# A change to a kernel

A Trainium2 kernel in raw Bass. Each change is traced through the code before it is run; then its result is given, and at the end why.

## The inputs

The reference program's inputs, by name, type and shape:

~~~text
x: float32 [3125, 64]
src: int32 [53125]
dst: int32 [53125]
edge_type_8: int32 [53125]
edge_weight: float32 [53125]
L0_gnn_weight_r: float32 [8, 64, 64]
L1_gnn_W_attn: float32 [64, 128]
L1_gnn_b_attn: float32 [64]
L1_gnn_w_out: float32 [64]
L2_gnn_Wxz: float32 [3, 64, 64]
L2_gnn_bxz: float32 [64]
L2_gnn_Whz: float32 [3, 64, 64]
L2_gnn_bhz: float32 [64]
L2_gnn_Wxr: float32 [3, 64, 64]
L2_gnn_bxr: float32 [64]
L2_gnn_Whr: float32 [3, 64, 64]
L2_gnn_bhr: float32 [64]
L2_gnn_Wxh: float32 [3, 64, 64]
L2_gnn_bxh: float32 [64]
L2_gnn_Whh: float32 [3, 64, 64]
L2_gnn_bhh: float32 [64]
L3_gnn_weight: float32 [64, 64]
L3_gnn_bias: float32 [64]
~~~

## The kernel

This version passes the check below. Parts that the changes do not touch are left out, as marked.

~~~python
from contextlib import ExitStack
import concourse.bass as bass
from concourse import mybir
from concourse.alu_op_type import AluOpType as ALU
F32, I32, BF16, I16 = mybir.dt.float32, mybir.dt.int32, mybir.dt.bfloat16, mybir.dt.int16
ACT = mybir.ActivationFunctionType
AX = mybir.AxisListType
PE_ENGINE = mybir.EngineType.PE
def gnn_kernel(nc, ins, out):
    P = 128
    N, D = ins["x"].shape
    E = ins["src"].shape[0]
    R = ins["L0_gnn_weight_r"].shape[0]
    NB = -(-N // P)
    NFULL = N // P
    NREST = N - NFULL * P
    T = -(-E // P)
    H = 8
    IT = T // (2 * H)
    assert IT * 2 * H == T and N < NB * P
    TC = -(-T // P)
    TL = T - (TC - 1) * P
# ... lines 23 to 31 stand in the diff
    CELLS = NODES * EXT
    DUMP = CELLS + (1 << 14)
    PAIRS = DUMP + T * P
    ZERO_STEPS = NB
    VB = N // P
# ... lines 37 to 42 left out
    MAIN = VB * P // BANK
# ... lines 44 to 46 left out
    GT = 4
    NG = -(-NB // GT)
# ... lines 49 to 57 left out
    with ctx:
        def sb(name, shape, dt=F32):
            return ctx.enter_context(nc.sbuf_tensor(name, shape, dt))
        def ps(name, shape, dt=F32):
            return ctx.enter_context(nc.psum_tensor(name, shape, dt))
        def sem(name):
            return ctx.enter_context(nc.semaphore(name))
        relation_rows = nc.dram_tensor("relation_rows", [NB * P, R * D], F32).ap()
        attention_rows = nc.dram_tensor("attention_rows", [NB * P, 2 * D], F32).ap()
# ... lines 67 to 70 left out
        def carve(mem, at, shape, dt=F32):
            n = 1
            for x in shape:
                n *= x
            words = n // 2 if dt in (BF16, I16) else n
            view = mem[:, at:at + words]
            view = view if dt == F32 else view.bitcast(dt)
# ... lines 78 to 84 stand in the diff
        tile_block, at = carve(big, at, [T])
        tile_ends, at = carve(big, at, [2, T])
        raw_dst, at = carve(big, at, [TC, P], I32)
        raw_src, at = carve(big, at, [TC, P], I32)
        raw_type, at = carve(big, at, [TC, P], I32)
        raw_weight, at = carve(big, at, [TC, P])
        src_hi_i, at = carve(big, at, [TC, P], I32)
        src_lo_i, at = carve(big, at, [TC, P], I32)
# ... lines 93 to 95 left out
        for _ in range(6):
# ... lines 97 to 99 left out
        local_bf, at = carve(big, at, [TC, P], BF16)
        idx_rel, at = carve(big, at, [T], I32)
        col_hi, at = carve(big, at, [T])
        col_lo, at = carve(big, at, [T])
        col_key, at = carve(big, at, [T])
        dump_at, at = carve(big, at, [T])
        dup_right, at = carve(big, at, [T, 7], BF16)
        degree_parts = dup_right[:, :, 0:3]
        w_rel, at = carve(big, at, [R, D])
        assert at <= T * D
        key_ring, eq = [], []
        at = 0
        for h in range(2):
            view, at = carve(big, at, [H * P])
            key_ring.append(view)
            view, at = carve(big, at, [H, P], BF16)
            eq.append(view)
        dup_seen, at = carve(big, at, [T + 2 * H, 4])
# ... lines 118 to 126 stand in the diff
        carried, at = carve(big, at, [EB - VB, NODES], BF16)
        Tx1, at = carve(big, at, [NB, D])
        assert at <= end
        support, at = carve(big, end, [EB, D])
        assert at <= T * D
        idx_src = sb("idx_src", [P, T], I32)
        col_local = sb("col_local", [P, T])
# ... lines 134 to 139 left out
        weight_e = score
# ... lines 141 to 160 left out
        dup_mask = sb("dup_mask", [P, 4])
# ... lines 162 to 165 left out
        ident = sb("ident", [P, P])
# ... lines 167 to 173 stand in the diff
        w_attn = sb("w_attn", [D, 2 * D])
        w_attn_t = sb("w_attn_t", [D, 2, D])
        b_attn = sb("b_attn", [P, D])
# ... lines 177 to 183 left out
        X = sb("X", [P, NB, D])
        Hn = sb("Hn", [P, NB, D])
        stat = [sb(f"stat{i}", [P, NB, 1]) for i in range(6)]
# ... lines 187 to 190 left out
        stage_mem = sb("stage_mem", [P, NB * 2 * D])
        stage = stage_mem[:, :].rearrange("p (b c) -> p b c", b=NB)
        xc, at = carve(stage_mem, 0, [NB, D])
        sq, _ = carve(stage_mem, at, [NB, D])
        shifted, at = carve(stage_mem, 0, [T])
        shift, at = carve(stage_mem, at, [T])
# ... lines 197 to 236 stand in the diff
        h_stack, at = carve(rings, at, [NODES])
        ext_t, _ = carve(rings, at, [BANK])
        ext_rest, at = carve(rings, at + BANK, [EB - VB, D])
# ... lines 240 to 254 stand in the diff
        raw_loaded = sem("raw_loaded")
# ... lines 256 to 274 left out
        mm_taken = [sem(f"mm_taken{k}") for k in range(4)]
        table_staged = sem("table_staged")
        passes = ["rel", "att"]
        table_stored = {k: sem(f"table_stored_{k}") for k in [*passes, "gcn"]}
        idx_copied = {k: sem(f"idx_copied_{k}") for k in passes}
        gathered = {k: [sem(f"gathered_{k}{h}") for h in range(2)] for k in passes}
        FREED = 2 * IT + 2
# ... lines 282 to 299 stand in the diff
        cells_turned = sem("cells_turned")
# ... lines 301 to 315 left out
        Tx1_ready = sem("Tx1_ready")
# ... lines 317 to 328 stand in the diff
        edge_vals_ready = sem("edge_vals_ready")
# ... lines 330 to 337 left out
        gates_done = sem("gates_done")
# ... lines 339 to 345 stand in the diff
        def nodes_of(i):
            if i == MAIN:
# ... lines 348 to 502 left out
        def _(pool):
# ... lines 504 to 516 left out
            pool.memset(zeros[:, :], 0.0).then_inc(consts_ready, 1)
            pool.iota(ext_col[:, :, 0], [[P, TC]], base=N - 1, channel_multiplier=1,
                      allow_small_or_imprecise_dtypes=True).then_inc(consts_ready, 1)
            pool.iota(lane_i[:, :], [[0, 4]], base=0, channel_multiplier=1).then_inc(consts_ready, 1)
            pool.iota(group_at[:, :], [[1, 4]], base=0, channel_multiplier=0).then_inc(consts_ready, 1)
            pool.iota(dump_at, [[P, T]], base=DUMP, channel_multiplier=1,
                      allow_small_or_imprecise_dtypes=True).then_inc(consts_ready, 1)
# ... lines 524 to 542 stand in the diff
                            ).then_inc(gathered[key][h], 16)
            def scatter(first, end):
                for t in range(first, end):
                    done = scattered[t // H % 2]
                    if t % H == 0 and t >= 2 * H:
                        pool.wait_ge(done, 16 * H * (t // (2 * H)))
# ... lines 549 to 561 stand in the diff
            pool.iota(node_at[:, VB * P:NODES], [[1, NODES - VB * P]], base=VB * P, channel_multiplier=0
                      ).then_inc(node_at_ready, 1)
            pool.wait_ge(table_stored["gcn"], 16)
# ... lines 565 to 569 left out
        def _(act):
            def std(k):
                act.wait_ge(var_ready, k + 1)
                act.activation(stat[3][:, :, :], stat[2][:, :, :], ACT.Sqrt).then_inc(std_ready, 1)
            def take_turned(s, to):
                for g in range(NG):
# ... lines 576 to 578 left out
                    act.activation(to[:, g * GT * P:g * GT * P + w], work[n % 2][0:D, 0:w], ACT.Copy
# ... lines 580 to 607 stand in the diff
                               banks[MAIN].rearrange("p (q b c) -> p q b c", q=QUADS, c=32), ACT.Copy).then_inc(ext_t_ready, 1)
            def take_extra(n, half):
                for g in range(NG):
                    w = min(GT, NB - g * GT) * P
                    act.wait_ge(extra_done, n + g + 1)
                    act.activation(h_stack[half * D:(half + 1) * D, g * GT * P:g * GT * P + w],
                                   work[3][half * D:(half + 1) * D, 0:w], ACT.Copy).then_inc(extra_taken, 1)
            def take_banks(k):
                for i in range(0, MAIN + 1, 2):
                    act.wait_ge(sums_done, k * (MAIN - 1) + (i + 1 if i < MAIN else 1))
                    act.activation(nodes_of(i), bank_cells(i), ACT.Copy).then_inc(bank_by_act, 1)
            std(0)
            for g in range(-(-PAIRED // GT)):
                w = min(GT, PAIRED - g * GT) * P
                act.wait_ge(pair_turned, g + 1)
                act.activation(hT_pair[:, g * GT * P:g * GT * P + w], work[g % 2][:, 0:w], ACT.Copy).then_inc(pair_taken, 1)
            for b in range(NB):
# ... lines 625 to 636 stand in the diff
            def attention_step(it, last):
                for h in range(2):
                    act.wait_ge(gathered["att"][h], (it + 1) * (16 * H))
                    if not last:
                        copy_indices(idx_src, it + 1, h, idx_copied["att"])
                    act.activation(edge_rows[:, bass.ds(it * (2 * H) + h * H, H), 0:D], rows2[h][:, :, D:2 * D],
                                   ACT.Copy).then_inc(rows_kept, 1)
                    act.wait_ge(bank_read, it * 2 + h + 3)
                    act.activation(msg[h][:, :, :], msg[h][:, :, :], ACT.Tanh).then_inc(tanh_ready, 1)
            with act.Fori(0, IT - 1) as it:
                attention_step(it, False)
# ... lines 648 to 654 stand in the diff
            take_banks(0)
# ... lines 656 to 668 left out
        def _(pe):
# ... lines 670 to 679 left out
            def clear(bank):
# ... lines 681 to 717 stand in the diff
                              ).then_inc(slot_free[key], 1)
                with pe.Fori(0, IT) as it:
                    for h in range(2):
                        _, at = nc.values_load_multi_w_load_instructions(
                            block_at[0:1, bass.ds(it * (2 * H) + h * H, H)], engines=[PE_ENGINE],
                            min_val=0, max_val=NB - 1,
                            skip_runtime_bounds_check_because="a node's block, below NB")
# ... lines 725 to 738 stand in the diff
                return pe.matmul(bank[half * D:(half + 1) * D, 0:w], rows_, cells, start=False, stop=False,
                                 skip_group_check=True)
# ... lines 741 to 846 left out
            for i in range(2):
                t = pe.transpose(work[3][0:D, i * D:(i + 1) * D], w_attn[:, i * D:(i + 1) * D], ident[0:D, 0:D])
# ... lines 849 to 859 stand in the diff
                    pe.wait_ge(mm_taken[1], g - 1)
                for b in range(g * GT, min((g + 1) * GT, NB)):
                    c = (b - g * GT) * P
# ... lines 863 to 869 stand in the diff
            for c in range(TC):
# ... lines 871 to 881 left out
            for i in range(2):
                for c in range(TC):
                    k = P if c < TC - 1 else TL
                    t = pe.matmul(work[1][0:k, i * TC + c:i * TC + c + 1], carries[0:1, i, c * P:c * P + k],
                                  ident[0:1, 0:1], start=True, stop=True)
            t.then_inc(carries_turned, 1)
# ... lines 888 to 899 stand in the diff
                turn_extra(6, Tx1, 1, 1 + NG + 1, b)
                g = b - 6 - NG
                if 0 <= g < NG:
                    pe.wait_ge(extra_taken, 1 + NG + 1 + NG + g)
                    for x in range(g * GT, min((g + 1) * GT, NB)):
                        c = (x - g * GT) * P
                        m = pe.matmul(work[3][:, c:c + 2 * D], h_stack[:, x * P:(x + 1) * P],
                                      w_stack[:, :, :].rearrange("d g f -> d (g f)"), start=True, stop=True,
                                      skip_group_check=True)
# ... lines 909 to 959 left out
        def _(dve):
            steps = [0]
            def then(ins):
                steps[0] += 1
                ins.then_inc(vec, 1)
                dve.wait_ge(vec, steps[0])
            def per_node(a):
                return a[:, :, :].to_broadcast([P, NB, D])
            def layernorm(k, sqrt_no):
# ... lines 969 to 973 left out
                dve.tensor_scalar(stat[2][:, :, :], stat[0][:, :, :], 1.0 / D, EPS, ALU.mult, ALU.add).then_inc(var_ready, 1)
                dve.wait_ge(std_ready, sqrt_no)
# ... lines 976 to 987 stand in the diff
                for w in range(2):
                    o = dve.tensor_scalar(onehot_t[h][:, w, :], local_ring[h][:, :], iota_part[:, w:w + 1], None,
# ... lines 990 to 1062 stand in the diff
                then(dve.tensor_tensor(rest, v, three[:, :, 0:1], ALU.subtract))
                then(dve.tensor_copy(three[:, :, 1:2], rest))
                then(dve.tensor_tensor(three[:, :, 2:3], rest, three[:, :, 1:2], ALU.subtract))
            def indices(key, out):
                then(dve.tensor_tensor(key_off, key, dump_at, ALU.subtract))
                then(dve.scalar_tensor_tensor(key_off, seen, 2.0, key_off, ALU.is_lt, ALU.mult))
                dve.tensor_tensor(out[:, :], key_off, dump_at, ALU.add).then_inc(idx_ready, 1)
# ... lines 1070 to 1152 left out
            dve.wait_ge(attn_w_turned, 1)
# ... lines 1154 to 1179 stand in the diff
            dve.tensor_tensor(stat[2][:, :, :], stat[0][:, :, :], stat[4][:, :, :], ALU.add).then_inc(var_ready, 1)
# ... lines 1181 to 1187 left out
            for g in range(NG):
                bs = slice(g * GT, min((g + 1) * GT, NB))
                n = bs.stop - bs.start
# ... lines 1191 to 1202 stand in the diff
            dve.sem_inc(rows_free["att"], 2)
            dve.sem_inc(bank_read, 2)
# ... lines 1205 to 1217 left out
                    dve.sem_inc(rows_free["att"], 1)
# ... lines 1219 to 1257 left out
                    then(dve.tensor_tensor(V[0:rows_, cs, e], V[0:rows_, cs, e], carry_cols[0:rows_, i, cs], ALU.max))
# ... lines 1259 to 1276 stand in the diff
            dve.tensor_tensor(T_rows, Hn[:, :, :], per_node(dis), ALU.mult).then_inc(rows_scaled, 1)
            then(dve.tensor_tensor(bias_cheb[:, :, :], b_cheb[:, 0, :, :], b_cheb[:, 1, :, :], ALU.add))
# ... lines 1279 to 1286 left out
            for g in range(NG):
                bs = slice(g * GT, min((g + 1) * GT, NB))
# ... lines 1289 to 1349 left out
    shape = inputs["x"].shape
# ... lines 1351 to 1354 left out
~~~

## The check

Each version is built for the chip and then run in the instruction-level simulator with its race detector on. The run must end, and the outputs must be finite and agree with the reference within bounds. A version can fail by a data race, a semaphore race, a deadlock, NaN or inf, wrong values, a read of memory that it has not written, or a refusal by the build. The simulator fills memory that was never written with NaN and refuses most reads of bytes that still belong to an earlier tile.

## Change 1, to the kernel above

~~~diff
--- before.py
+++ after.py
@@ -23,9 +23,8 @@
     EFULL = E // P
     EREST = E - EFULL * P
     BANK = 512
-    ACC_BANKS = -(-(NB + 1) * D // BANK)
-    COUNTS = ACC_BANKS * BANK - 4 * (NB + 1)
-    assert COUNTS >= (NB + 1) * D
+    D1 = D + 1
+    PER_BANK = BANK // D1
     EB = -(-(N + T - 1) // P)
     EXT = EB * P
     NODES = NB * P
@@ -78,7 +77,7 @@
             if len(shape) == 2:
                 view = view.rearrange("p (a b) -> p a b", a=shape[0])
             return view, at + words
-        big = sb("big", [P, T * D])
+        big = sb("big", [P, T * D1])
         edge_rows = big[:, :].rearrange("p (t c) -> p t c", t=T)
         relation_stage, at = carve(big, 0, [NB, R * D])
         hT_pair, at = carve(big, at, [PAIRED * P])
@@ -118,9 +117,7 @@
         seen, at = carve(big, at, [T])
         key_off, at = carve(big, at, [T])
         assert at <= NB * R * D
-        pd, _ = carve(big, NB * R * D, [NB, D])
-        pd_rest, _ = carve(big, NB * R * D + NB * D, [NB, D])
-        hT_att, _ = carve(big, NB * R * D + 2 * NB * D, [NODES])
+        hT_att, _ = carve(big, NB * R * D, [NODES])
         hT_att = hT_att[0:D]
         slot_mem, at = carve(big, 0, [SLOTS, SLOT])
         turned_cells, end = carve(big, at, [TURNS, SLOT])
@@ -167,7 +164,6 @@
         iota_wide, _ = carve(big, 0, [2 * P])
         iota_row = sb("iota_row", [P, NB + 1])
         iota_bf = sb("iota_bf", [P, 2 * P], BF16)
-        ones_bf = sb("ones_bf", [P, 1], BF16)
         iota_part = sb("iota_part", [P, NB])
         zeros = sb("zeros", [P, BANK], BF16)
         fold_ident = sb("fold_ident", [P, D])
@@ -197,40 +193,39 @@
         expo, at = carve(stage_mem, at, [T])
         carry_f, at = carve(stage_mem, at, [2, T])
         carry_b, at = carve(stage_mem, at, [2, T])
-        count_parts, _ = carve(stage_mem, 3 * T, [T, 3], BF16)
-        weight_rest, _ = carve(stage_mem, 5 * T, [T, 1])
         degree_rest, _ = carve(stage_mem, 0, [T, 1])
         assert at <= NB * 2 * D
         carries = sb("carries", [1, 2, T])
         carry_cols = sb("carry_cols", [P, 2, TC])
         idx_ring = [sb(f"idx_ring{h}", [P, H], I32) for h in range(2)]
-        HOT, ROW, PART = H * (P + P // 2 + 2 * NB), H * 2 * D, H * 3 * D // 2
-        RINGS = 2 * (HOT + ROW + PART + 2 * H * D)
+        HOT, ROW = H * (2 * P + P // 2 + 2 * NB), H * 2 * D
+        RINGS = 2 * (HOT + ROW + 2 * H * D)
         rings = sb("rings", [P, RINGS])
         hot_ring = [rings[:, h * HOT:(h + 1) * HOT] for h in range(2)]
         row_ring = [rings[:, 2 * HOT + h * ROW:2 * HOT + (h + 1) * ROW] for h in range(2)]
-        part_ring = [rings[:, 2 * (HOT + ROW) + h * PART:2 * (HOT + ROW) + (h + 1) * PART] for h in range(2)]
         rows2 = [carve(row_ring[h], 0, [H, 2 * D])[0] for h in range(2)]
-        rows = [carve(row_ring[h], 0, [H, D])[0] for h in range(2)]
+        rows = [rows2[h][:, :, 0:D1] for h in range(2)]
         msg = [carve(rings, RINGS - (h + 1) * H * D, [H, D])[0] for h in range(2)]
         rest = [carve(rings, RINGS - (h + 3) * H * D, [H, D])[0] for h in range(2)]
-        parts = [carve(part_ring[h], 0, [H, 3 * D], BF16)[0] for h in range(2)]
         onehot, onehot_lo, onehot_hi, hi_parts = [], [], [], []
         onehot_t, local_ring = [], []
         for h in range(2):
             at = 0
-            for kept, shape in ((onehot, [H, 2 * P]), (onehot_lo, [H, P]), (onehot_hi, [H, NB]), (hi_parts, [H, 3 * NB])):
+            view, at = carve(hot_ring[h], at, [H, 2 * P])
+            onehot.append(view)
+            for kept, shape in ((onehot_lo, [H, P]), (onehot_hi, [H, NB]), (hi_parts, [H, 3 * NB])):
                 view, at = carve(hot_ring[h], at, shape, BF16)
                 kept.append(view)
             view, at = carve(hot_ring[h], 0, [H * P], BF16)
             local_ring.append(view)
-            view, at = carve(hot_ring[h], at, [2, H * P], BF16)
+            view, at = carve(hot_ring[h], at, [2, H * P])
             onehot_t.append(view)
+            assert at <= HOT
         V, at = carve(hot_ring[0], 0, [TC, P])
         prefix, at = carve(hot_ring[0], at, [TC, P])
         suffix, at = carve(hot_ring[1], 0, [TC, P])
-        attend_mem = sb("attend_mem", [P, (NB + 1) * 3 * D // 2])
-        attend_dst, _ = carve(attend_mem, 0, [NB + 1, 3 * D], BF16)
+        attend_mem = sb("attend_mem", [P, (NB + 1) * D])
+        attend_dst, _ = carve(attend_mem, 0, [NB + 1, D])
         T_rows, _ = carve(attend_mem, 0, [NB, D])
         sums_t, at = carve(rings, 0, [NODES])
         node_at, _ = carve(rings, 0, [NODES], I16)
@@ -240,15 +235,14 @@
         ext_parts, at = carve(rings, at, [EB - VB, 3 * D], BF16)
         assert at <= RINGS
         above = sb("above", [P, 1])
-        acc = ps("acc", [P, ACC_BANKS * BANK])
-        work = [ps(f"work{i}", [P, BANK]) for i in range(4)]
-        banks = [acc[:, i * BANK:(i + 1) * BANK] for i in range(ACC_BANKS)] + [w[:, :] for w in work]
-        assert ACC_BANKS == 4 and MAIN == 6
-        def rows_in(bank):
-            return bank[:, :].rearrange("p (t d) -> p t d", t=H)
-        msg_agg = [rows_in(work[h]) for h in range(2)]
-        rest_in = {"rel": [rows_in(work[1])] * 2, "agg": [rows_in(work[2 + h]) for h in range(2)]}
-        table_banks = [*banks[0:ACC_BANKS], *banks[ACC_BANKS + 2:]]
+        acc = ps("acc", [P, 8 * BANK])
+        banks = [acc[:, i * BANK:(i + 1) * BANK] for i in range(8)]
+        work = banks[4:8]
+        assert MAIN == 6 and (NB + 1) * P <= (MAIN + 1) * BANK and (NB + 1) % GT * P + 3 * NB <= BANK
+        node_sums = acc[0:D1]
+        degree_bank, dup_bank = work[2], work[3]
+        degree_at = (NB + 1) * P - MAIN * BANK
+        table_banks = [*banks[0:4], *banks[6:8]]
         raw_cleared = sem("raw_cleared")
         x_cleared = sem("x_cleared")
         consts_ready = sem("consts_ready")
@@ -282,18 +276,18 @@
         sum_passes = ["rel", "agg"]
         slot_free = {k: sem(f"slot_free_{k}") for k in [*sum_passes, "att"]}
         onehot_ready = {k: sem(f"onehot_ready_{k}") for k in [*sum_passes, "att"]}
-        msg_ready = {k: sem(f"msg_ready_{k}") for k in sum_passes}
-        part1_ready = {k: sem(f"part1_ready_{k}") for k in sum_passes}
-        rest_ready = {k: sem(f"rest_ready_{k}") for k in sum_passes}
-        part2_ready = {k: sem(f"part2_ready_{k}") for k in sum_passes}
         rows_free = {k: sem(f"rows_free_{k}") for k in passes}
         sums_taken = {k: sem(f"sums_taken_{k}") for k in sum_passes}
+        dups_read = sem("dups_read")
+        rows_copied = sem("rows_copied")
+        sums_by_act = sem("sums_by_act")
+        sums_by_dve = sem("sums_by_dve")
+        nodes_turned = sem("nodes_turned")
         keys_stored = sem("keys_stored")
         keys_here = [sem(f"keys_here{h}") for h in range(2)]
         keys_read = sem("keys_read")
         ext_loaded = sem("ext_loaded")
         ext_cleared = sem("ext_cleared")
-        dups_taken = sem("dups_taken")
         idx_ready = sem("idx_ready")
         zeroed = sem("zeroed")
         scattered = [sem(f"scattered{h}") for h in range(2)]
@@ -317,12 +311,12 @@
         last_done = sem("last_done")
         support_here = sem("support_here")
         local_here = [sem(f"local_here{h}") for h in range(2)]
-        pd_ready = sem("pd_ready")
         bank_read = sem("bank_read")
         tanh_ready = sem("tanh_ready")
         rows_kept = sem("rows_kept")
         prod_ready = sem("prod_ready")
         hi_ready = sem("hi_ready")
+        ones_ready = sem("ones_ready")
         scores_ready = sem("scores_ready")
         shifted_ready = sem("shifted_ready")
         scores_turned = sem("scores_turned")
@@ -339,7 +333,7 @@
         vec = sem("vec")
         out_stored = sem("out_stored")
         RAW_LOADS = 4 * 3 + 5
-        CONSTS = 14
+        CONSTS = 13
         PASS_SLOTS = VSLOTS + NB
         EXT_LOADS = EB - VB + 1
         block = ctx.enter_context(nc.Block())
@@ -524,19 +518,19 @@
             pool.wait_ge(consts_ready, 8)
             pool.affine_select(out=ident[:, :], in_=ident[:, :], compare_op=ALU.not_equal, fill=1.0,
                                base=0, pattern=[[-1, P]], channel_multiplier=1).then_inc(consts_ready, 1)
-            pool.memset(ones_bf[:, :], 1.0).then_inc(consts_ready, 1)
             pool.tensor_copy(iota_row[:, :], iota_wide[:, 0:NB + 1]).then_inc(consts_ready, 1)
             pool.tensor_copy(iota_bf[:, :], iota_wide).then_inc(consts_ready, 1)
             pool.memset(attend_dst[:, NB, :], 0.0).then_inc(consts_ready, 1)
             pool.memset(same_flags[:, TC * P:TC * P + 1], 0.0).then_inc(consts_ready, 1)
-            def gather(key, table, ring, width, stores):
+            def gather(key, table, ring, width, stores, shares):
                 pool.wait_ge(table_stored[key], 16 * stores)
                 with pool.Fori(0, IT) as it:
                     for h in range(2):
-                        pool.wait_ge(rows_free[key], it * 2 + h + 1)
                         pool.wait_ge(idx_copied[key], it * 2 + h + 1)
-                        pool.nop(nofuse=True)
                         for u in range(H):
+                            if u % (H // shares) == 0:
+                                pool.wait_ge(rows_free[key], it * (2 * shares) + (h * shares + u * shares // H + 1))
+                                pool.nop(nofuse=True)
                             pool.indirect_dma_start(
                                 ring[h][:, u, 0:width], None, table,
                                 bass.IndirectOffsetOnAxis(ap=idx_ring[h][:, u:u + 1], axis=0),
@@ -549,13 +543,14 @@
                     pool.indirect_dma_start(pairs_by_src, bass.IndirectOffsetOnAxis(ap=idx_by_src[:, t:t + 1], axis=0),
                                             pair_val[:, t:t + 1], None).then_inc(done, 16)
             pair_val = dup_val[:, 2 * H:]
-            gather("rel", relation_rows.rearrange("n (r f) -> (n r) f", r=R), rows, D, 5)
+            pool.wait_ge(ones_ready, 2)
+            gather("rel", relation_rows.rearrange("n (r f) -> (n r) f", r=R), rows, D, 5, 2)
             pool.wait_ge(zeroed, 16 * ZERO_STEPS)
             pool.wait_ge(idx_ready, 1)
             scatter(0, EARLY)
-            gather("att", attention_rows, rows2, 2 * D, 1)
+            gather("att", attention_rows, rows2, 2 * D, 1, 1)
             scatter(EARLY, T)
-            pool.wait_ge(slot_free["agg"], FREED)
+            pool.wait_ge(nodes_turned, 2)
             for k in range(SPANS - 1):
                 pool.iota(node_at[:, k * SPAN_CELLS:(k + 1) * SPAN_CELLS], [[32, QUADS], [P, SPAN], [1, 32]],
                           base=k * SPAN_CELLS, channel_multiplier=0).then_inc(node_at_ready, 1)
@@ -580,28 +575,24 @@
                                    ).then_inc(turn_taken, 1)
             def copy_indices(index, it, h, sem):
                 act.activation(idx_ring[h][:, :], index[:, bass.ds(it * (2 * H) + h * H, H)], ACT.Copy).then_inc(sem, 1)
-            def split_messages(key, index=None):
-                if index is not None:
+            def feed_relations():
+                for h in range(2):
+                    copy_indices(idx_rel, 0, h, idx_copied["rel"])
+                with act.Fori(0, IT - 1) as it:
                     for h in range(2):
-                        copy_indices(index, 0, h, idx_copied[key])
-                def step(it, last):
+                        act.wait_ge(gathered["rel"][h], (it + 1) * (16 * H))
+                        copy_indices(idx_rel, it + 1, h, idx_copied["rel"])
+            def copy_rows():
+                with act.Fori(0, IT) as it:
                     for h in range(2):
-                        if key == "rel":
-                            act.wait_ge(slot_free[key], it * 2 + h + 1)
-                            source = rows[h]
-                        else:
-                            act.wait_ge(msg_ready[key], it * 2 + h + 1)
-                            source = msg_agg[h]
-                        if index is not None:
-                            act.wait_ge(gathered[key][h], (it + 1) * (16 * H))
-                            if not last:
-                                copy_indices(index, it + 1, h, idx_copied[key])
-                        act.activation(parts[h][:, :, 0:D], source[:, :, :], ACT.Copy).then_inc(part1_ready[key], 1)
-                        act.wait_ge(rest_ready[key], it * 2 + h + 1)
-                        act.activation(parts[h][:, :, D:2 * D], rest_in[key][h], ACT.Copy).then_inc(part2_ready[key], 1)
-                with act.Fori(0, IT - 1) as it:
-                    step(it, False)
-                step(IT - 1, True)
+                        act.wait_ge(slot_free["agg"], it * 2 + h + 1)
+                        act.activation(rows[h][:, :, :], edge_rows[:, bass.ds(it * (2 * H) + h * H, H), :], ACT.Copy
+                                       ).then_inc(rows_copied, 1)
+            def take_sums(key):
+                act.wait_ge(slot_free[key], FREED)
+                for i in range(0, MAIN + 1, 2):
+                    w = min(BANK, NODES - i * BANK)
+                    act.activation(sums_t[0:D1, i * BANK:i * BANK + w], banks[i][0:D1, 0:w], ACT.Copy).then_inc(sums_by_act, 1)
             def take_ext(k):
                 act.wait_ge(slot_done, k * PASS_SLOTS + VSLOTS)
                 act.activation(ext_t.rearrange("p (b q c) -> p q b c", q=QUADS, c=32),
@@ -625,12 +616,13 @@
                 act.wait_ge(mm_done[0], b + 1)
                 act.activation(relation_stage[:, b, :], table_banks[b % len(table_banks)], ACT.Copy).then_inc(mm_taken[0], 1)
             act.wait_ge(prep_taken, 1)
-            split_messages("rel", idx_rel)
+            feed_relations()
+            take_sums("rel")
             act.wait_ge(var_ready, 2)
             act.activation(stat[3][:, :, :], stat[2][:, :, :], ACT.Sqrt).then_inc(std_ready, 1)
             std(2)
             take_turned(0, hT_att)
-            act.wait_ge(pd_ready, 1)
+            act.wait_ge(mm_taken[1], NG)
             for h in range(2):
                 copy_indices(idx_src, 0, h, idx_copied["att"])
             act.wait_ge(idx_ready, 1)
@@ -648,7 +640,9 @@
             attention_step(IT - 1, True)
             act.wait_ge(expo_ready, 1)
             act.activation(weight_e[:, :], expo[:, :], ACT.Exp).then_inc(weight_ready, 1)
-            split_messages("agg")
+            act.wait_ge(ones_ready, 3)
+            copy_rows()
+            take_sums("agg")
             std(3)
             take_ext(0)
             take_extra(1, 0)
@@ -681,37 +675,47 @@
                 return pe.matmul(bank, zeros[:, 0:P], zeros[:, :], start=True, stop=False, skip_group_check=True)
             def clear_sums(key, wait=None):
                 if wait is not None:
-                    pe.wait_ge(wait, 1)
-                for i in range(ACC_BANKS):
+                    pe.wait_ge(wait, 2)
+                for i in range(MAIN + 1):
                     m = clear(banks[i])
-                    if i >= ACC_BANKS - 2:
+                    if i >= MAIN - 1:
                         m.then_inc(slot_free[key], 1)
-            def add_up(key, counted):
+            def add_up(key):
                 with pe.Fori(0, IT) as it:
                     for h in range(2):
                         _, at = nc.values_load_multi_w_load_instructions(
                             block_at[0:1, bass.ds(it * (2 * H) + h * H, H)], engines=[PE_ENGINE], min_val=0, max_val=NB - 1,
                             skip_runtime_bounds_check_because="a node's block, below NB")
-                        pe.wait_ge(onehot_ready[key], it * 2 + h + (2 if key == "rel" else 1))
+                        pe.wait_ge(onehot_ready[key], it * 2 + h + 1)
+                        if key == "rel":
+                            pe.wait_ge(gathered[key][h], (it + 1) * (16 * H))
+                        else:
+                            pe.wait_ge(rows_copied, it * 2 + h + 1)
                         for u in range(H):
-                            there = acc[:, bass.ds(at[u] * D, 2 * D)]
-                            n, what = counted(it, h * H + u)
-                            counts_there = acc[:, bass.ds(at[u] * 3 + COUNTS, 6)]
                             for w in range(2):
-                                hot = onehot[h][:, u, w * P:(w + 1) * P]
-                                for k in range(3):
-                                    m = pe.matmul(there[:, w * D:(w + 1) * D], hot,
-                                                  parts[h][:, u, k * D:(k + 1) * D],
-                                                  start=False, stop=False, skip_group_check=True)
-                                m = pe.matmul(counts_there[:, 3 * w:3 * w + n], hot, what,
+                                m = pe.matmul(node_sums[:, bass.ds(at[u] * P + w * P, P)], rows[h][:, u, :],
+                                              onehot[h][:, u, w * P:(w + 1) * P],
                                               start=False, stop=False, skip_group_check=True)
                             if key == "rel":
-                                m = pe.matmul(work[0][:, 0:3 * NB], onehot_lo[h][:, u, :], hi_parts[h][:, u, :],
-                                              start=False, stop=False, skip_group_check=True)
-                                m = pe.matmul(work[2 + h][:, u * 7:(u + 1) * 7], eq[h][:, u, :],
+                                if u % (H // 2) == H // 2 - 1:
+                                    m.then_inc(rows_free[key], 1)
+                                m = pe.matmul(degree_bank[:, degree_at:degree_at + 3 * NB], onehot_lo[h][:, u, :],
+                                              hi_parts[h][:, u, :], start=False, stop=False, skip_group_check=True)
+                        if key == "rel":
+                            pe.wait_ge(dups_read, it * 2 + h + 2)
+                            for u in range(H):
+                                m = pe.matmul(dup_bank[:, u * 7:(u + 1) * 7], eq[h][:, u, :],
                                               dup_right[:, bass.ds(it * (2 * H) + (h * H + u), 1), :]
                                               .rearrange("p a c -> p (a c)"), start=True, stop=True, skip_group_check=True)
                         m.then_inc(slot_free[key], 1)
+            def turn_nodes(k):
+                pe.wait_ge(sums_by_act, (k + 1) * (MAIN // 2 + 1))
+                pe.wait_ge(sums_by_dve, (k + 1) * (MAIN // 2))
+                for b in range(NB):
+                    c = b // PER_BANK * BANK + b % PER_BANK * D1
+                    t = pe.matmul(acc[:, c:c + D1], sums_t[0:D1, b * P:(b + 1) * P], ident[0:D1, 0:D1],
+                                  start=True, stop=True, skip_group_check=True)
+                t.then_inc(nodes_turned, 1)
             def look_up(key):
                 for h in range(2):
                     pe.matmul(work[2 + h][:, :], zeros[:, 0:P], zeros[:, :], start=True, stop=True
@@ -725,14 +729,10 @@
                         pe.wait_ge(onehot_ready[key], it * 2 + h + 1)
                         pe.wait_ge(bank_read, it * 2 + h + 1)
                         for u in range(H):
-                            there = (attend_dst[:, :, :].rearrange("p b c -> p (b c)")
-                                     [:, bass.ds(at[u] * (3 * D), 6 * D)])
+                            there = (attend_dst[:, :, :].rearrange("p b c -> p (b c)")[:, bass.ds(at[u] * D, 2 * D)])
                             for w in range(2):
-                                for part in range(3):
-                                    m = pe.matmul(work[2 + h][:, u * D:(u + 1) * D],
-                                                  onehot_t[h][:, w, u * P:(u + 1) * P],
-                                                  there[:, (3 * w + part) * D:(3 * w + part + 1) * D],
-                                                  start=(w == 0 and part == 0), stop=False, skip_group_check=True)
+                                m = pe.matmul(work[2 + h][:, u * D:(u + 1) * D], onehot_t[h][:, w, u * P:(u + 1) * P],
+                                              there[:, w * D:(w + 1) * D], start=(w == 0), stop=False, skip_group_check=True)
                         m.then_inc(slot_free[key], 1)
             def rows_times(bank, half, rows_, cells):
                 w = cells.shape[-1]
@@ -849,11 +849,11 @@
             t.then_inc(attn_w_turned, 1)
             pe.wait_ge(tile_info_ready, 1)
             pe.wait_ge(attn_w_taken, 1)
-            pe.matmul(work[0][:, 0:3 * NB], zeros[:, 0:P], zeros[:, 0:3 * NB], start=True, stop=False, skip_group_check=True)
             clear_sums("rel")
-            add_up("rel", counted=lambda it, u: (1, ones_bf[:, :]))
+            add_up("rel")
+            turn_nodes(0)
             turn(0, Hn, 2)
-            pe.wait_ge(dups_taken, 2)
+            pe.wait_ge(dups_read, 2 * IT + 2)
             for g in range(NG):
                 pe.wait_ge(turn_taken, g + 1)
                 if g >= 2:
@@ -863,7 +863,6 @@
                     m = pe.matmul(work[2 + g % 2][:, c:c + 2 * D], hT_att[:, b * P:(b + 1) * P],
                                   w_attn_t[:, :, :].rearrange("d a j -> d (a j)"), start=True, stop=True)
                 m.then_inc(mm_done[1], 1)
-            pe.wait_ge(pd_ready, 1)
             pe.wait_ge(mm_taken[1], NG)
             look_up("att")
             pe.wait_ge(shifted_ready, 1)
@@ -888,12 +887,12 @@
             pe.wait_ge(max_ready, 1)
             for c in range(TC):
                 k = P if c < TC - 1 else TL
-                t = pe.transpose(work[2][:, c * P:c * P + k], prefix[0:k, c, :], ident[0:k, 0:k])
+                t = pe.transpose(work[3][:, c * P:c * P + k], prefix[0:k, c, :], ident[0:k, 0:k])
             t.then_inc(max_turned, 1)
             clear_sums("agg", sums_taken["rel"])
-            add_up("agg", counted=lambda it, u: (3, count_parts[:, bass.ds(it * (2 * H) + u, 1), :]
-                                                 .rearrange("p a c -> p (a c)")))
-            pe.wait_ge(sums_taken["agg"], 1)
+            add_up("agg")
+            turn_nodes(1)
+            pe.wait_ge(sums_taken["agg"], 2)
             propagate(0, lambda b: turn_extra(6, Hn, 0, 1, b))
             turn_sums(0)
             def second_extra(b):
@@ -976,12 +975,6 @@
                 then(dve.reciprocal(stat[4][:, :, :], stat[3][:, :, :]))
                 then(dve.tensor_tensor(sq[:, :, :], xc[:, :, :], per_node(stat[4]), ALU.mult))
                 dve.tensor_single_scalar(Hn[:, :, :], sq[:, :, :], 0.0, ALU.max).then_inc(h_ready, 1)
-            def split():
-                part = [attend_dst[:, 0:NB, k * D:(k + 1) * D] for k in range(3)]
-                then(dve.tensor_copy(part[0], pd))
-                then(dve.tensor_tensor(pd_rest, pd, part[0], ALU.subtract))
-                then(dve.tensor_copy(part[1], pd_rest))
-                dve.tensor_tensor(part[2], pd_rest, part[1], ALU.subtract).then_inc(pd_ready, 1)
             def onehot_rows(key, here, it, h):
                 dve.wait_ge(here[h], (it + 1) * 16)
                 dve.wait_ge(slot_free[key], it * 2 + h + 1)
@@ -990,73 +983,74 @@
                                           ALU.is_equal)
                 o.then_inc(onehot_ready[key], 1)
             def take_dups(it, h):
-                got = work[2 + h][:, 0:7 * H].rearrange("p (u k) -> p u k", k=7)
+                got = dup_bank[:, 0:7 * H].rearrange("p (u k) -> p u k", k=7)
                 cols = bass.ds(it * (2 * H) + h * H, H)
                 dve.tensor_reduce(dup_val[:, cols], got[:, :, 0:3], AX.X, ALU.add)
                 return dve.tensor_tensor(dup_seen[:, cols, :], got[:, :, 3:7],
-                                         dup_mask[:, :].unsqueeze(1).to_broadcast([P, H, 4]), ALU.mult)
-            def split_rest(key, it, h, source):
-                dve.wait_ge(part1_ready[key], it * 2 + h + 1)
-                if key == "rel":
-                    dve.wait_ge(onehot_ready[key], it * 2 + h + 1)
-                return dve.tensor_tensor(rest_in[key][h], source[:, :, :], parts[h][:, :, 0:D], ALU.subtract
-                                         ).then_inc(rest_ready[key], 1)
-            def split_last(key, it, h):
-                dve.wait_ge(part2_ready[key], it * 2 + h + 1)
-                return dve.tensor_tensor(parts[h][:, :, 2 * D:3 * D], rest_in[key][h], parts[h][:, :, D:2 * D],
-                                         ALU.subtract)
-            def make_messages(key, weight):
-                if key == "rel":
-                    dve.sem_inc(rows_free[key], 2)
-                    dve.sem_inc(keys_read, 2)
-                    dve.sem_inc(onehot_ready[key], 1)
+                                         dup_mask[:, :].unsqueeze(1).to_broadcast([P, H, 4]), ALU.mult
+                                         ).then_inc(dups_read, 1)
+            def relation_hots():
+                dve.sem_inc(rows_free["rel"], 4)
+                dve.sem_inc(keys_read, 2)
+                dve.wait_ge(table_stored["rel"], 16 * 5)
                 with dve.Fori(0, IT) as it:
                     for h in range(2):
                         cols = bass.ds(it * (2 * H) + h * H, H)
-                        dve.wait_ge(slot_free[key], it * 2 + h + 1)
-                        if key == "rel":
-                            dve.wait_ge(gathered[key][h], (it + 1) * (16 * H))
-                            take_dups(it, h)
-                            source = rows[h]
-                        else:
-                            source = msg_agg[h]
-                            dve.tensor_tensor(msg_agg[h], edge_rows[:, cols, :],
-                                              weight[:, cols].unsqueeze(2).to_broadcast([P, H, D]), ALU.mult
-                                              ).then_inc(msg_ready[key], 1)
-                        if key == "rel":
-                            dve.tensor_tensor(onehot_hi[h][:, :, :],
-                                              iota_row[:, 0:NB].unsqueeze(1).to_broadcast([P, H, NB]),
-                                              col_hi[:, cols].unsqueeze(2).to_broadcast([P, H, NB]),
-                                              ALU.is_equal).then_inc(hi_ready, 1)
+                        dve.wait_ge(slot_free["rel"], it * 2 + h + 1)
+                        take_dups(it, h)
+                        dve.tensor_tensor(onehot_hi[h][:, :, :],
+                                          iota_row[:, 0:NB].unsqueeze(1).to_broadcast([P, H, NB]),
+                                          col_hi[:, cols].unsqueeze(2).to_broadcast([P, H, NB]),
+                                          ALU.is_equal).then_inc(hi_ready, 1)
+                        dve.wait_ge(keys_here[h], (it + 1) * 16)
+                        for u in range(H):
+                            col = bass.ds(it * (2 * H) + (h * H + u), 1)
+                            o = dve.tensor_scalar(eq[h][:, u, :], key_ring[h][:, u * P:(u + 1) * P], col_key[:, col], None,
+                                                  ALU.is_equal)
+                        o.then_inc(keys_read, 1)
                         for u in range(H):
                             col = bass.ds(it * (2 * H) + (h * H + u), 1)
                             dve.tensor_scalar(onehot[h][:, u, :], iota_bf[:, :], col_local[:, col], None, ALU.is_equal)
-                            if key == "rel":
-                                dve.tensor_scalar(onehot_lo[h][:, u, :], iota_bf[:, 0:P], col_lo[:, col], None, ALU.is_equal)
-                            if key == "rel" and u == 1:
-                                dve.wait_ge(hi_ready, it * 2 + h + 1)
-                                dve.tensor_tensor(hi_parts[h].rearrange("p t (k b) -> p t k b", k=3),
-                                                  onehot_hi[h].unsqueeze(2).to_broadcast([P, H, 3, NB]),
-                                                  degree_parts[:, cols, :].unsqueeze(3).to_broadcast([P, H, 3, NB]),
-                                                  ALU.mult)
-                            if u == H // 2 - 1:
-                                split_rest(key, it, h, source)
-                                if key == "rel":
-                                    dve.wait_ge(rest_ready[key], it * 2 + h + 1)
-                                    dve.sem_inc(rows_free[key], 1)
-                        if key == "rel":
-                            dve.wait_ge(keys_here[h], (it + 1) * 16)
-                            for u in range(H):
-                                col = bass.ds(it * (2 * H) + (h * H + u), 1)
-                                o = dve.tensor_scalar(eq[h][:, u, :], key_ring[h][:, u * P:(u + 1) * P], col_key[:, col], None,
-                                                      ALU.is_equal)
-                            o.then_inc(keys_read, 1)
-                        split_last(key, it, h).then_inc(onehot_ready[key], 1)
+                            dve.tensor_scalar(onehot_lo[h][:, u, :], iota_bf[:, 0:P], col_lo[:, col], None, ALU.is_equal)
+                        dve.wait_ge(hi_ready, it * 2 + h + 1)
+                        dve.tensor_tensor(hi_parts[h].rearrange("p t (k b) -> p t k b", k=3),
+                                          onehot_hi[h].unsqueeze(2).to_broadcast([P, H, 3, NB]),
+                                          degree_parts[:, cols, :].unsqueeze(3).to_broadcast([P, H, 3, NB]), ALU.mult
+                                          ).then_inc(onehot_ready["rel"], 1)
+            def weighted_hots():
+                with dve.Fori(0, IT) as it:
+                    for h in range(2):
+                        dve.wait_ge(slot_free["agg"], it * 2 + h + 1)
+                        for u in range(H):
+                            col = bass.ds(it * (2 * H) + (h * H + u), 1)
+                            o = dve.tensor_scalar(onehot[h][:, u, :], iota_bf[:, :], col_local[:, col], weight_e[:, col],
+                                                  ALU.is_equal, ALU.mult)
+                        o.then_inc(onehot_ready["agg"], 1)
             S = acc[:, 0:NB * D].rearrange("p (b d) -> p b d", b=NB)
             count = stat[5]
-            def take_counts():
-                then(dve.tensor_reduce(count[:, :, :], acc[:, COUNTS:COUNTS + 3 * NB].rearrange("p (b k) -> p b k", k=3),
-                                       AX.X, ALU.add))
+            whole_banks = NB // PER_BANK * PER_BANK
+            def node_parts(to):
+                n = whole_banks // PER_BANK
+                got = acc[:, 0:n * BANK].rearrange("p (a x) -> p a x", a=n)[:, :, 0:PER_BANK * D1]
+                left = acc[:, n * BANK:n * BANK + (NB - whole_banks) * D1]
+                return ((to[:, 0:whole_banks, :].rearrange("p (a j) c -> p a j c", a=n),
+                         got.rearrange("p a (j c) -> p a j c", c=D1)),
+                        (to[:, whole_banks:NB, :], left.rearrange("p (j c) -> p j c", c=D1)))
+            def take_sums(key):
+                dve.wait_ge(slot_free[key], FREED)
+                for i in range(1, MAIN + 1, 2):
+                    dve.tensor_copy(sums_t[0:D1, i * BANK:(i + 1) * BANK], banks[i][0:D1, :]).then_inc(sums_by_dve, 1)
+            def take_counts(k):
+                dve.wait_ge(nodes_turned, k + 1)
+                for to, got in node_parts(count):
+                    o = dve.tensor_copy(to, got[..., D:D1])
+                then(o)
+            def divided_sums(key):
+                then(dve.reciprocal(stat[4][:, :, :], stat[0 if key == "rel" else 1][:, :, :]))
+                for (to, got), (by, _) in zip(node_parts(xc), node_parts(stat[4])):
+                    dve.tensor_tensor(to, got[..., 0:D], by.to_broadcast([*to.shape]), ALU.mult
+                                      ).then_inc(sums_taken[key], 1)
+                dve.wait_ge(sums_taken[key], 2)
             def split_columns(values, three, rest):
                 v = values[:, :].unsqueeze(2)
                 then(dve.tensor_copy(three[:, :, 0:1], v))
@@ -1154,26 +1148,28 @@
             dve.tensor_copy(w_attn_t[:, :, :].rearrange("d a j -> d (a j)"), work[3][0:D, 0:2 * D]).then_inc(attn_w_taken, 1)
             dve.wait_ge(ext_loaded, 16 * EXT_LOADS)
             dve.tensor_copy(ext_node_f[:, :], ext_node[:, :])
-            make_messages("rel", None)
+            for h in range(2):
+                dve.memset(rows[h][:, :, D:D1], 1.0).then_inc(ones_ready, 1)
+            relation_hots()
+            dve.wait_ge(slot_free["rel"], FREED - 1)
+            take_dups(IT, 0)
             dve.wait_ge(slot_free["rel"], FREED)
-            for h in range(2):
-                take_dups(IT, h).then_inc(dups_taken, 1)
-            dve.wait_ge(dups_taken, 2)
+            take_dups(IT, 1)
+            take_sums("rel")
+            dve.wait_ge(dups_read, 2 * IT + 2)
             then(dve.tensor_reduce(seen, dup_seen[:, 2 * H:, :], AX.X, ALU.add))
             indices(col_key, idx_by_src)
-            take_counts()
+            take_counts(0)
             then(dve.tensor_single_scalar(stat[0][:, :, :], count[:, :, :], 1.0, ALU.max))
             then(dve.tensor_single_scalar(stat[1][:, :, :], count[:, :, :], 1.0, ALU.min))
-            then(dve.reciprocal(stat[4][:, :, :], stat[0][:, :, :]))
-            dve.tensor_tensor(xc[:, :, :], S, per_node(stat[4]), ALU.mult).then_inc(sums_taken["rel"], 1)
-            dve.wait_ge(sums_taken["rel"], 1)
+            divided_sums("rel")
             then(dve.tensor_single_scalar(sq[:, :, :], xc[:, :, :], 1.0 - KEEP, ALU.mult))
             then(dve.scalar_tensor_tensor(xc[:, :, :], Hn[:, :, :], KEEP, sq[:, :, :], ALU.mult, ALU.add))
             then(dve.scalar_tensor_tensor(sq[:, :, :], xc[:, :, :], 0.0, Hn[:, :, :], ALU.max, ALU.subtract))
             then(dve.tensor_tensor(xc[:, :, :], sq[:, :, :], per_node(stat[1]), ALU.mult))
             then(dve.tensor_tensor(sq[:, :, :], xc[:, :, :], Hn[:, :, :], ALU.add))
             then(dve.tensor_tensor(X[:, :, :], X[:, :, :], sq[:, :, :], ALU.add))
-            then(dve.tensor_reduce(stat[5][:, :, :], work[0][:, 0:3 * NB].rearrange("p (k b) -> p b k", k=3), AX.X, ALU.add))
+            then(dve.tensor_reduce(stat[5][:, :, :], degree_bank[:, degree_at:degree_at + 3 * NB].rearrange("p (k b) -> p b k", k=3), AX.X, ALU.add))
             then(dve.tensor_single_scalar(stat[1][:, :, :], stat[5][:, :, :], 0.0, ALU.is_gt))
             then(dve.tensor_tensor(stat[0][:, :, :], stat[5][:, :, :], stat[1][:, :, :], ALU.mult))
             then(dve.tensor_scalar(stat[4][:, :, :], stat[1][:, :, :], -1.0, 1.0, ALU.mult, ALU.add))
@@ -1191,12 +1187,12 @@
                 dve.wait_ge(mm_done[1], g + 1)
                 got = work[2 + g % 2][:, 0:n * 2 * D].rearrange("p (b a j) -> p b a j", b=n, a=2)
                 dve.tensor_copy(stage[:, bs, 0:D], got[:, :, 0, :])
-                dve.tensor_tensor(pd[:, bs, :], got[:, :, 1, :], b_attn[:, :].unsqueeze(1).to_broadcast([P, n, D]),
+                dve.tensor_tensor(attend_dst[:, bs, :], got[:, :, 1, :], b_attn[:, :].unsqueeze(1).to_broadcast([P, n, D]),
                                   ALU.add).then_inc(mm_taken[1], 1)
             dve.wait_ge(h_ready, 2)
             dve.tensor_copy(stage[:, :, D:2 * D], Hn[:, :, :]).then_inc(table_staged, 1)
             dve.wait_ge(mm_taken[1], NG)
-            split()
+            dve.memset(edge_rows[:, :, D:D1], 1.0).then_inc(ones_ready, 1)
             then(dve.scalar_tensor_tensor(rest[0][:, 0, :], w_out[:, :], -1.0, w_out[:, :], ALU.mult, ALU.max))
             then(dve.tensor_reduce(above[:, :], rest[0][:, 0, :], AX.X, ALU.add))
             then(dve.tensor_scalar(above[:, :], above[:, :], 1.0 + 2.0 ** -10, 1.0, ALU.mult, ALU.add))
@@ -1259,18 +1255,15 @@
             then(scans())
             dve.tensor_tensor(flat(prefix), flat(prefix), flat(suffix), ALU.max).then_inc(max_ready, 1)
             dve.wait_ge(max_turned, 1)
-            then(dve.tensor_scalar(shift, work[2][:, 0:T], above[:, 0:1], None, ALU.subtract))
+            then(dve.tensor_scalar(shift, work[3][:, 0:T], above[:, 0:1], None, ALU.subtract))
             dve.tensor_tensor(expo, score[:, :], shift, ALU.subtract).then_inc(expo_ready, 1)
             dve.wait_ge(weight_ready, 1)
-            split_columns(weight_e, count_parts, weight_rest)
-            make_messages("agg", weight_e)
-            dve.wait_ge(slot_free["agg"], FREED)
-            take_counts()
+            weighted_hots()
+            take_sums("agg")
+            take_counts(1)
             then(dve.tensor_single_scalar(stat[0][:, :, :], count[:, :, :], 0.0, ALU.is_equal))
             then(dve.tensor_tensor(stat[1][:, :, :], stat[0][:, :, :], count[:, :, :], ALU.add))
-            then(dve.reciprocal(stat[4][:, :, :], stat[1][:, :, :]))
-            dve.tensor_tensor(xc, S, per_node(stat[4]), ALU.mult).then_inc(sums_taken["agg"], 1)
-            dve.wait_ge(sums_taken["agg"], 1)
+            divided_sums("agg")
             then(dve.tensor_tensor(X[:, :, :], X[:, :, :], xc, ALU.add))
             layernorm(2, 4)
             dve.wait_ge(h_ready, 3)
~~~

### Trace

1. The diff, in order.
 - Constants: ACC_BANKS and COUNTS go; D1 = D+1 and PER_BANK come.
 - `big` grows to T*D1; edge_rows becomes [T, D1]. pd and pd_rest go; hT_att moves down.
 - ones_bf, count_parts, weight_rest and part_ring go; CONSTS drops 14 to 13.
 - onehot and onehot_t become fp32; rows becomes a D1-wide view of rows2; attend_dst becomes fp32 [NB+1, D].
 - PSUM: acc takes all 8 banks, work = banks 4..7, degree_bank = bank 6, dup_bank = bank 7.
 - Semaphores: dups_read, rows_copied, sums_by_act, sums_by_dve, nodes_turned and ones_ready arrive; the split semaphores leave.
 - Pool gather gets `shares`; ACT gets feed_relations, copy_rows and take_sums.
 - PE sums are transposed (node_sums[D1, nodes]), then turn_nodes.
 - DVE gets relation_hots, weighted_hots, node_parts and divided_sums.

2. Sizes. MAIN = VB*P//BANK = 6 and the assert (NB+1)*P <= 3584 put VB in 24..27; `(NB+1)%GT*P + 3*NB <= 512` is also asserted. w_stack and the 2*D slices of GT nodes within 512 give D <= 64. NB = VB+1 since N < NB*P and VB = N//P. take_sums on DVE copies banks 1, 3, 5 whole; ACT copies 0, 2, 4, 6 with w = NODES-3072 for bank 6. So 3 increments on DVE (MAIN//2) and 4 on ACT (MAIN//2+1), matching turn_nodes.

3. Does `stat` accept D1-wide layout in PSUM? With D = 64, D1 = 65 and PER_BANK = 7. NB = 25: banks 0..3, the last holding 4 nodes. turn_nodes writes banks 0..3, columns up to 455. node_parts: n = 3, left = 4 nodes. Both loops give two pieces, so `sums_taken` reaches 2. If NB were 28 the left slice would be empty, but (NB+1)*P <= 3584 excludes 28. This closes.

4. clear_sums: banks 0..6, with `i >= MAIN-1` giving increments at 5 and 6, so slot_free starts at 2. add_up adds one per slot: 2*IT+2 = FREED. dup_bank is not cleared; its matmuls use start=True. A start clears the written bits of bank 7 only, and the sums live in 0..6. Is the first take_dups (slot_free >= 1, it=0) a read of unwritten bank 7? work[3] was written earlier by the w_attn transpose into work[3][0:D, 0:2D], which covers 64 partitions and 128 columns, whereas take_dups reads all 128 partitions and 56 columns. The former code did the same on work[2] and work[3]; earlier writers of partitions 64..127 in bank 7 are `table_banks = [*banks[0:4], *banks[6:8]]`: relation tables over full banks of R*D columns. Bank 7 is therefore written whole when NB >= 6. The junk lands at dup_val columns 0..2H-1, outside pair_val. That closes.

5. Bank order for take_dups. At slot s (= it*2+h), DVE waits slot_free >= s+1; slots 0 and 1 pass on the clears, slot s on add_up slot s-2. It reads bank 7 and increments dups_read to s+1. PE at slot s waits dups_read >= s+2, that is DVE's slot s+1 read, before writing bank 7. DVE's slot s+1 waits slot_free >= s+2, meaning PE slot s-1 done. So PE slot s-1's dups are read at DVE slot s+1, before PE slot s overwrites. After the loop: `take_dups(IT, 0)` at FREED-1, giving 2*IT+1, which PE's last slot 2*IT-1 needs: s+2 = 2*IT+1. Then FREED, second take. Total 2*IT+2. No deadlock, since FREED-1 = 2*IT+1 is reached after slot 2*IT-2.

6. rows_free. DVE adds 4 first; PE adds one at u = 3 and u = 7, so 4 per iteration. Pool waits it*4 + h*2 + {1, 2}. At it=1, h=0, u=0: 5, meaning PE slot 0's first half done. At u=4: 6. The nop after the wait sits before each share. For att, shares=1 gives it*2+h+1 as formerly. Is the pool's index ring free? idx_copied is still waited; ACT refills idx_ring after gathered reached (it+1)*128. Good. rows width is D while the D column holds ones, set by memset; `pool.wait_ge(ones_ready, 2)` is ahead of the gather.

7. Who writes the ones column region before? rows overlays row_ring in `rings`, and hot_ring sits below. Earlier users of rings are not shown before the relation pass. The memset runs after `ext_loaded`. For the agg pass, edge_rows column D is memset after the attention table is built, and copy_rows copies D1 columns to rows, waiting ones_ready 3.

8. Does the memset of edge_rows[:, :, D] hit live data in `big`? edge_rows with stride D1 strides over all of big, T*D1 words. hT_att lives at NB*R*D of NODES words; relation_stage, seen and key_off lie below it. The memset follows `mm_taken[1] >= NG`, so every PE read of hT_att is over. idx_by_src, from key_off, is written out by indices earlier; dup_seen sits lower in big and was reduced. But `dup_val`/pair_val are read by the scatter; carve position is on left-out lines. The Pool scatter runs beside attention, and ACT already wrote edge_rows 0:D there, which covers nearly all of big, so pair_val cannot be in big in the passing code. The relation table stores were waited by table_stored. eq, key_ring and dup_right were read by PE before FREED.

9. ACT writes edge_rows in attention with the same stride; column D is not touched. hT_att on ACT: take_turned writes, then `wait mm_taken[1] NG`. Does take_turned(0, hT_att) wait for the PE eq reads? The transposes follow add_up on PE. Good.

10. hT_att is NODES words at NB*R*D: does it lie within dup_seen? `assert at <= NB*R*D` holds the others below. Good.

11. PSUM hazards after turn_nodes(0). PE overwrites banks 0..3 after sums_by_act >= 4 and sums_by_dve >= 3. DVE reads by nodes_turned. Then PE `turn(0, Hn, 2)` uses work banks, presumably work[0]/work[1] = banks 4, 5 (take_turned shows work[n % 2]). Their sums were copied before turn_nodes began. The att mm writes work[2 + g%2] = banks 6 and 7. Bank 6 also holds the degree sums, at degree_at, which DVE reads by `tensor_reduce(stat[5], degree_bank...)`. PE waits turn_taken, dups_read; Hn (h_ready 2) is produced by DVE layernorm after the degree read? The turn waits h_ready 2, and the degree reduce precedes stat[2] "var_ready" in the printed order, which is the dis std, and layernorm(1) comes after X is updated. In the printed order X is updated, then the degree reduce follows at once, then the var_ready increment for dis; ACT has `wait var_ready 2` (its own Sqrt) then `std(2)`, var_ready 3. So the second layernorm comes after, on the same DVE queue, with `then` waits. ordered.

12. Does ACT reading bank 6 in take_sums meet the DVE reading bank 6's degree at once? ACT's last activation reads banks[6][0:D1, 0:w]. DVE's degree read occurs after take_counts(0) waits nodes_turned, itself after all sums_by_act. Closed. Does DVE's dup read of bank 7 meet anyone? ACT only reads even banks up to 6. DVE 1, 3, 5. Closed.

13. sums_t is carved at `rings` 0 with NODES words. Its writers, ACT and DVE, wait slot_free FREED, so onehots are unread by then. Is rows' ones column overwritten? NODES = 3200 at NB = 25. HOT = 8*(256+64+50) = 2960, so 2*HOT = 5920; sums_t ends at 3200, inside hot_ring[1]. rows is untouched. Gathering for att into rows2 overwrites column D anyway, later recopied. In the agg pass copy_rows writes rows while tanh ran earlier on msg. Does weighted_hots write onehot over V, prefix, suffix while PE transposes prefix? DVE waited max_turned. Good.

14. take_sums in DVE for "rel": hi_parts/onehot writes complete via onehot_ready; ordered.

15. For agg, clear_sums waits sums_taken["rel"] >= 2, then clears banks 0..6. Does it clear bank 4..6 while DVE/ACT still reads? Bank 7 = work[3] holds max_turned, moved there for exactly that: DVE reads shift from work[3]; not cleared. Carries in work[1] (bank 5) were read by carry_cols before max_ready, which PE waits. work[0] scores turned: read before carries. Bank 6, work[2]: read before max_ready, which PE waits. Closed.

16. add_up agg: rows_copied >= s+1 and onehot_ready >= s+1. ACT waits slot_free["agg"] s+1. `onehot_ready["rel"]` starts at 0 and DVE gives one per slot; consistent. Multiple waiters on monotone counts are fine; sums_taken both increments are DVE.

17. relation_hots writes hot_ring after table_stored 80: ring clash with iota_wide? no, that is in big, and CONSTS counts 13 after one removed. DVE same-engine hazards: onehot_hi to hi_parts waits hi_ready. rows_free gate by dve.sem_inc and PE: counts only rise.

18. fp32 matmul operands: rows fp32 stationary 128x65, onehot fp32 moving 128 columns. Output acc[0:D1] at a dynamic column at*128 + w*128, 128 aligned, never crossing a bank. For at = NB-1, w=1 the block NB covers to (NB+1)*P <= 3584. Degree columns start at (NB+1)*P-3072, clear of it. Transposed one-hot matmul of fp32 in turn_nodes uses ident fp32. Look_up's attend_dst[NB] is memset to zero by Pool; the rest is by mm_taken writes, waited by PE.

19. weighted_hots: tensor_scalar with pointer scalars col_local and weight_e, both fp32, same dtype. iota_bf is bf16 input, output fp32. Legal. xc `by.to_broadcast([*to.shape])` on a 4-D piece with last dim 1 is legal in form. xc lies in stage_mem; in agg it overlays shift/expo, dead after weight_ready.

20. SBUF: big grows T words, onehot up; attend_mem and parts shrink. HOT grows H*P = 1024 words per ring, PART shrinks H*96 = 768, so +2 KiB; T words extra; attend_mem falls by 13*64 words = 3.3 KiB. Net small.

21. Pool's node_at iota writes rings 0 after nodes_turned 2: sums_t reads done by PE. The DVE/ACT parts are earlier. Closed.

22. Nothing found fails. The riskiest access is bank 7's dup reading beside PE writes, closed by `pe.wait_ge(dups_read, it * 2 + h + 2)`; the forecast is a pass, with left-out carve lines and the SBUF limit as residual risk.

Verdict before the run: it passes the check (chance of passing: 66 in 100).

### Result

The version passed the check. It also gave the right result on a Trainium2 chip.

## Why change 1 passed

A near version failed with a data race:

~~~text
RaceCondition: Single-core race (core 0)
WRITE(big) without proper synchronization with prior op READ(big) that updates table_stored_rel to 32, but this WRITE only waited on table_stored_rel >= 0. The prior op is SDMA packets on HWDGE queue of SP (qSPDynamicHW) engines 0,1,2,3,4,5,6,7,8,9,10,11,12,13,14,15 (#46 on engine 0).
Prior Instruction I-105 :  SP DMACopy wait:S[mm_taken0]>=10 out=[dt.float32@relation_rows_set+327680:[[512, 128], [65536, 5], [1, 512]]] in=[dt.float32@big_set+2560:[[27040, 128], [512, 5], [1, 512]]] queue=qSPDynamicHW mode=Copy oob_is_err=True cce_op=AluOpType.bypass single_packet=False ant_dge_precooked=True  update:S[table_stored_rel]+=16
[cut]
~~~

From that version to this one (the hunks that bear on the fault; 4 others are left out):

~~~diff
--- before.py
+++ after.py
@@ -993,4 +993,5 @@
                 dve.sem_inc(rows_free["rel"], 4)
                 dve.sem_inc(keys_read, 2)
+                dve.wait_ge(table_stored["rel"], 16 * 5)
                 with dve.Fori(0, IT) as it:
                     for h in range(2):
~~~

The place most easily broken was the reuse of `big`. Before the change, DVE's relation loop waited on `gathered[key][h]` before `take_dups`, and Pool's gathers start only after `pool.wait_ge(table_stored[key], 16 * stores)`, with 5 stores. So DVE could not write over `relation_stage` until every table store had read it. The change moves the gathered wait to PE, and `dve.wait_ge(table_stored["rel"], 16 * 5)` restores that order.

The near version lacks this line, and its message says so: the write waited on `table_stored_rel >= 0` against the second store, which raises it to 32. That store reads columns 2560 to 5119 of `big`. By the carve order `eq[1]` fills 2560 to 3071 and `dup_seen` starts at 3072. The printed part of the message does not name the writer; likely it is `take_dups` writing `dup_seen`, DVE's first write in that range. The Trainium skill's DMA page says that the completion semaphore is the ordering a kernel author has over a DMA; the message applies it to a write over bytes that a DMA still reads.

The 4 other hunks between the two versions are left out, and the message says nothing of them. In change 1 `clear_sums("agg")` now clears bank 6, so a `shift` read left on `work[2]` would likely race with it; before the change only banks 0 to 3 were cleared.

The trace in hindsight. The pass was reached, but the protecting wait only in passing. Step 8 says "The relation table stores were waited by table_stored" and step 17 names table_stored 80, tying it to `hot_ring`; neither sets the wait against the relation loop's writes of `eq` and `dup_seen`, which lie in `big`. Step 15 does give the reason for `work[3]`.

Step 2 is false: "put VB in 24..27". `(NB+1)*P <= 3584` gives NB at most 27, so VB is 24 to 26.

Step 8 is wrong that PE read `key_ring`: DVE reads it, to make `eq`. Step 8 infers where `dup_val` lies, its line being left out; steps 11 and 15 lean partly on left-out lines. The build settles the SBUF space left open in step 22.

To carry over. When a change moves a wait to another engine, list what that wait also ordered on the old engine, above all writes into a buffer that an earlier DMA store still reads.
